# A change to a kernel

A Trainium2 kernel in raw Bass. Each change is traced through the code before it is run; then its result is given, and at the end why.

## The inputs

From the reference program:

~~~python
kernel_name = 'mk_flamingo_gated_d1_seqx_r4_f2d1d1'
~~~

The reference program's inputs, by name, type and shape:

~~~text
x: float32 [8, 512, 256]
ctx_1024: float32 [8, 1024, 256]
mask_BxSxS2_if1: int32 [8, 512, 1024]
g_xattn: float32 [1]
g_ffn: float32 [1]
L0_xattn_Wq: float32 [256, 256]
L0_xattn_bq: float32 [256]
L0_xattn_Wk: float32 [256, 256]
L0_xattn_bk: float32 [256]
L0_xattn_Wv: float32 [256, 256]
L0_xattn_bv: float32 [256]
L0_xattn_Wo: float32 [256, 256]
L0_xattn_bo: float32 [256]
L0_ffn_gate_w: float32 [8, 256]
L0_ffn_wi_gate: float32 [8, 1024, 256]
L0_ffn_wi_up: float32 [8, 1024, 256]
L0_ffn_wo: float32 [8, 256, 1024]
~~~

## The kernel

This version passes the check below. Parts that the changes do not touch are left out, as marked.

~~~python
from contextlib import ExitStack
import concourse.bass as bass
from concourse import mybir
F32 = mybir.dt.float32
F32R = mybir.dt.float32r
BF16 = mybir.dt.bfloat16
I32 = mybir.dt.int32
U32 = mybir.dt.uint32
ALU = mybir.AluOpType
ACT = mybir.ActivationFunctionType
AX_X = mybir.AxisListType.X
P = 128
# ... lines 13 to 16 left out
class Plan:
    def __init__(self, B, S, S2, D, E, F, H=16, topk=32):
        self.B, self.S, self.S2, self.D, self.E, self.F, self.H = B, S, S2, D, E, F, H
        self.DK = D // H
        self.HG = 4
        self.G = H // self.HG
        self.QT = S // P
        self.KB = S2 // P
        self.KD = D // P
        self.TERMS = 6
        self.KR = self.TERMS * self.DK
# ... lines 28 to 33 stand in the diff
        self.TOPK = topk
        self.ROUNDS = topk // 8
        self.CH = 24
        self.cut = [S2 * c // self.CH for c in range(self.CH + 1)]
        self.RA = 3
        self.NA = self.RA * self.CH
        self.NC = 8 + 8 * self.CH
        N = B * S
# ... lines 42 to 47 left out
def project(nc, pl, io, scr):
    QT, KB, KD, S, S2, D = pl.QT, pl.KB, pl.KD, pl.S, pl.S2, pl.D
    NH = S2 // 512
    with ExitStack() as ctx:
        sb = lambda name, shape, dt=F32: ctx.enter_context(nc.sbuf_tensor(name, shape, dt))
        psum = lambda name: ctx.enter_context(nc.psum_tensor(name, [P, 512], F32))
        sem = lambda name: ctx.enter_context(nc.semaphore(name))
# ... lines 55 to 58 left out
        ident = sb("p_ident", [P, P])
# ... lines 60 to 97 left out
        def _(sp):
# ... lines 99 to 102 left out
            sp.dma_start(bv[:], io["bv"].partition_broadcast(P)).then_inc(w_in, 16)
# ... lines 104 to 120 left out
            for u in range(2):
                sp.wait_ge(stored[u], 16 * STORES * (pl.B // 2))
        @block.gpsimd
        def _(pool):
            nc.gpsimd.memset(ident[:], 0.0).then_inc(id0, 1)
            nc.gpsimd.memset(vp[:], 0.0).then_inc(id0, 1)
            pool.wait_ge(id0, 2)
            nc.gpsimd.affine_select(out=ident[:], in_=ident[:], compare_op=ALU.not_equal, fill=1.0, base=0,
                                    pattern=[[-1, P]], channel_multiplier=1).then_inc(const_ready, 1)
            nc.gpsimd.memset(vp[:, :, :, :, pl.DK:pl.DK + 1], 1.0).then_inc(const_ready, 1)
            def load(n, u, first):
                if not first:
                    pool.wait_ge(xn_ready, n - 1)
                pool.dma_start(xin[:, u], io["x"][n].rearrange("(t p) d -> p t d", p=P)).then_inc(x_in[u], 16)
                if not first:
                    pool.wait_ge(a_full, (n - 1) * AF)
                pool.dma_start(ctxT[:, u], io["ctxT"][n].rearrange("(k p) s -> p k s", p=P)).then_inc(c_in[u], 16)
# ... lines 138 to 179 left out
        def _(act):
            act.wait_ge(w_in, 16 * 6)
            act.wait_ge(bqs_ready, 1)
            def batch(n, u, first):
# ... lines 184 to 194 left out
                for k in range(KD):
                    act.wait_ge(a_full, n * AF + f + 1)
                    nc.scalar.copy(xnT[:, k, :], ring_a[f % 4][:, 0:S]).then_inc(a_used, 1)
# ... lines 198 to 200 left out
                for m in range(KD):
                    act.wait_ge(a_full, n * AF + f + 1)
                    nc.scalar.activation(qf[:, u, m, :], ring_a[f % 4][:, 0:S], ACT.Identity,
                                         bias=bqs[:, m:m + 1], scale=float(pl.DK) ** -0.5).then_inc(a_used, 1)
# ... lines 205 to 207 left out
        def _(dve):
            dve.wait_ge(w_in, 16 * 6)
            nc.vector.tensor_scalar(bqs[:], bq[:], float(pl.DK) ** -0.5, None, ALU.mult).then_inc(bqs_ready, 1)
            dve.wait_ge(const_ready, 2)
            def batch(n, u, first):
                done = [0]
                def link(ins):
                    done[0] += 1
                    ins.then_inc(own, 1)
                    dve.wait_ge(own, done[0])
                dve.wait_ge(x_in[u], 16 if first else (n - u) * 8 + 16)
                for t in range(QT):
                    ins = nc.vector.bn_stats(stats[:, u, t, :], xin[:, u, t, :])
                link(ins)
                for t in range(QT):
                    ins = nc.vector.bn_aggr(mv[:, u, t, :], stats[:, u, t, :])
                link(ins)
                nc.vector.tensor_scalar(veps[:, u], mv[:, u, :, 1], LN_EPS, None, ALU.add).then_inc(ln_stats, 1)
                for f in range(VF):
# ... lines 227 to 229 left out
                    nc.vector.tensor_tensor(
# ... lines 231 to 233 left out
                        ALU.add).then_inc(v_used, 1)
# ... lines 235 to 238 left out
                for t in range(QT):
                    ins = nc.vector.tensor_scalar(xn[:, u, t, :], xin[:, u, t, :], mv[:, u, t, 0:1], rstd[:, u, t:t + 1],
                                                  ALU.subtract, ALU.mult)
                ins.then_inc(xn_ready, 1)
# ... lines 243 to 253 left out
            over(dve, pl.B, 2, batch)
def attend(nc, pl, io, scr, keep):
    G, TILES, KB, HG, DK, VW, KR, S, S2, QT = pl.G, pl.TILES, pl.KB, pl.HG, pl.DK, pl.VW, pl.KR, pl.S, pl.S2, pl.QT
    CH, NA, NC = pl.CH, pl.NA, pl.NC
    NT, NH = pl.ITER * TILES, pl.ITER * HG
    SHIFT = 3
    PAIRS = KB // 2
    FIRST = 9
    SCORES = 7
# ... lines 263 to 268 stand in the diff
        sb = lambda name, shape, dt=F32: ctx.enter_context(nc.sbuf_tensor(name, shape, dt))
        psum = lambda name, cols=512: ctx.enter_context(nc.psum_tensor(name, [P, cols], F32))
        sem = lambda name: ctx.enter_context(nc.semaphore(name))
        qs = sb("a_qs", [KR + SHIFT, 2, HG, S], BF16)
        ks = sb("a_ks", [KR + SHIFT, 2, HG, S2], BF16)
        vs = sb("a_vs", [P, 2, KB, HG * VW])
        ident = sb("a_ident", [P, P])
# ... lines 276 to 281 left out
        side = sb("a_side", [P, SIDES, S2], BF16)
        pT = sb("a_pT", [P, KB, S])
        cand = sb("a_cand", [P, 4, NC])
        top = sb("a_top", [P, 2, TILES, pl.TOPK])
        above = sb("a_above", [P, 2, TILES, 2])
        gone = sb("a_gone", [P, 2, 8 + NA])
        gone_two = sb("a_gone_two", [P, 2, 2 * CH])
        left = sb("a_left", [P, 2, 8 + NA])
        gap = sb("a_gap", [P, 8])
        next_under = sb("a_next_under", [P, 8])
        rest = sb("a_rest", [P, 2, QT])
        peak = sb("a_peak", [P, 2, QT, SHIFT], BF16)
# ... lines 294 to 303 stand in the diff
        ps_o = psum("a_ps_o")
        ps_u = psum("a_ps_u")
        ps_r = psum("a_ps_r")
        ps_c = psum("a_ps_c")
        set0 = sem("a_set0")
        consts = sem("a_consts")
        blank_ready = sem("a_blank_ready")
# ... lines 311 to 337 left out
        out_sb = sem("a_out_sb")
        out_turned = sem("a_out_turned")
# ... lines 340 to 342 left out
        summed = sem("a_summed")
# ... lines 344 to 352 left out
        def _(sp):
            mask_tiles = io["mask"].rearrange("b (t p) s -> (b t) p s", p=P)
            sp.wait_ge(blank_ready, 1)
            sp.wait_ge(consts, 1)
            for I in range(pl.ITER):
                u = I % 2
                if I >= 2:
                    sp.wait_ge(pv_done, 2 * HG * (I - 1))
                for dst, src, spans in ((ks, scr["k"][I], pl.k_spans), (qs, scr["q"][I], pl.q_spans)):
                    parts = src.rearrange("(r j) n -> r j n", j=HG)
                    for term, part, n in spans:
                        sp.dma_start(dst[term * DK:(term + n) * DK, u], parts[part * DK:(part + n) * DK]
                                     ).then_inc(loaded[u], 16)
                sp.dma_start(vs[:, u], scr["v"][I]).then_inc(loaded[u], 16)
                if I >= 2:
                    sp.wait_ge(mask_seen, I - 1)
                sp.dma_start(mask[:, u], mask_tiles[I]).then_inc(mask_in[u], 16)
                if I % 2 == 0:
                    sp.dma_start(scr["disp_z"][I // 2], blank[:]).then_inc(blanked, 16)
# ... lines 372 to 378 stand in the diff
                if T % TILES == 0:
                    pe.wait_ge(loaded[u], 16 * LOADS * (I // 2 + 1))
                if T:
                    pe.wait_ge(copied, T)
                for h in range(S2 // 512):
                    mm = nc.tensor.matmul(ps_s[:, h * 512:(h + 1) * 512], qs[0:KR, u, j, qt * P:(qt + 1) * P],
                                          ks[0:KR, u, j, h * 512:(h + 1) * 512], start=True, stop=True)
                mm.then_inc(scored, 1)
            def mark(H, n):
                u, j = H // HG % 2, H % HG
# ... lines 389 to 395 left out
                for i in range(2):
# ... lines 397 to 399 left out
                    for qt in range(QT):
                        nc.tensor.matmul(ps_e[:, i * S + qt * P:i * S + (qt + 1) * P], side[:, (QT * H + qt) % SIDES, keys],
                                         big[:], start=False, stop=False)
                    mm = nc.tensor.matmul(ps_e[:, i * S:(i + 1) * S], ks[:, u, j, keys], qs[:, u, j, :],
                                          start=False, stop=True)
                mm.then_inc(marked, 1)
            def count(T):
                I, i = T // TILES, T % TILES
                if i == 0 and I:
# ... lines 409 to 415 stand in the diff
            def turn_peak(H):
                pe.wait_ge(peaked, H + 1)
                if H:
                    pe.wait_ge(shifted, H)
                for qt in range(QT):
                    mm = nc.tensor.matmul(ps_r[KR:KR + SHIFT, qt * P:(qt + 1) * P], peak[:, H % 2, qt, :], identb[:],
                                          start=True, stop=True, tile_position=(0, KR))
                mm.then_inc(peak_turned, 1)
            def values(H, half):
                u, j = H // HG % 2, H % HG
                pe.wait_ge(expd, PAIRS * H + 2 * half + 2)
                if half == 0 and H:
                    pe.wait_ge(out_sb, H)
                for c in range(4):
                    k = 4 * half + c
                    mm = nc.tensor.matmul(ps_o[VW * c:VW * (c + 1), :], vs[:, u, k, VW * j:VW * (j + 1)], pT[:, k, :],
                                          start=(half == 0), stop=(half == 1), tile_position=(0, VW * c))
                mm.then_inc(pv_done, 1)
            def turn_out(H):
                pe.wait_ge(out_sb, H + 1)
# ... lines 436 to 440 left out
                mm.then_inc(out_turned, 1)
# ... lines 442 to 459 left out
        def _(act):
            def to_sides(T):
                act.wait_ge(under_set, T // QT * REST + T % QT - OWN + 1)
                if T >= SIDES:
                    act.wait_ge(marked, PAIRS * ((T - SIDES) // QT + 1))
                nc.scalar.activation(side[:, T % SIDES, :], sc[:, T % SCORES, :], ACT.Sign, bias=next_under[:, T % 8:T % 8 + 1],
                                     scale=-1.0).then_inc(sided[1], 1)
            def copy(T):
                act.wait_ge(scored, T + 1)
                if T >= SCORES:
                    act.wait_ge(*sided_by(T - SCORES))
                nc.scalar.copy(sc[:, T % SCORES, :], ps_s[:]).then_inc(copied, 1)
            def shift(H):
                u, j = H // HG % 2, H % HG
                act.wait_ge(peak_turned, H + 1)
                nc.scalar.copy(qs[KR:KR + SHIFT, u, j, :], ps_r[KR:KR + SHIFT, :]).then_inc(shifted, 1)
# ... lines 476 to 481 left out
            def take_out(H):
                act.wait_ge(pv_done, 2 * H + 2)
                if H >= 2:
                    act.wait_ge(out_turned, H - 1)
                nc.scalar.copy(outT[:, H % 2, :], ps_o[:]).then_inc(out_sb, 1)
            def count_mask(I):
                u = I % 2
                act.wait_ge(mask_in[u], 16 * (I // 2 + 1))
                if I:
                    act.wait_ge(mask_seen, I)
                nc.scalar.activation(sign[:], mask[:, u], ACT.Sign, accum_out=nonzero[:, I:I + 1]).then_inc(mask_seen, 1)
            def sum_counts(I):
# ... lines 494 to 500 stand in the diff
                if 0 <= s - 5 < NT and (s - 5) % QT >= OWN:
                    to_sides(s - 5)
                H, n = head_at(s, 7)
                if H is not None and n == 0:
                    shift(H)
                H, n = head_at(s, FIRST)
                if H is not None:
# ... lines 508 to 518 left out
        def _(dve):
            SLOTS = 8
            def chunks(T, n0, n1):
                c = cand[:, T % 4, :]
                for n in range(n0, n1):
                    ins = nc.vector.max(c[:, 8 + n:8 + n + 7 * CH + 1:CH], sc[:, T % SCORES, pl.cut[n]:pl.cut[n + 1]])
                if n1 == CH:
                    ins.then_inc(chunked, 1)
# ... lines 527 to 541 left out
            def round_of(T, r):
# ... lines 543 to 549 left out
                nc.vector.max(top[:, T // TILES % 2, T % TILES, 8 * r:8 * r + 8], src).then_inc(topped[r - 2], 1)
            def invert(H):
                dve.wait_ge(out_turned, H + 1)
                nc.vector.reciprocal(rden[:, H % 2, :], ps_u[:, 0:QT * VW].rearrange("p (t c) -> p t c", c=VW)[:, :, DK]
                                     ).then_inc(recip, 1)
            def normalise(H):
                I, j = H // HG, H % HG
                dve.wait_ge(recip, H + 1)
                nc.vector.tensor_tensor(attn[:, I // G * QT:(I // G + 1) * QT, (I % G * HG + j) * DK:(I % G * HG + j + 1) * DK],
                                        ps_u[:, 0:QT * VW].rearrange("p (t c) -> p t c", c=VW)[:, :, 0:DK],
                                        rden[:, H % 2, :].unsqueeze(2).broadcast_to([P, QT, DK]), ALU.mult
                                        ).then_inc(normed, 1)
            for s in range(END):
# ... lines 563 to 565 left out
                for p in range(SLOTS):
# ... lines 567 to 573 left out
                    if 0 <= T < NT:
                        if p == 0:
                            if T % TILES == 0 and T >= 2 * TILES:
                                dve.wait_ge(odd_set, T // TILES - 1)
# ... lines 578 to 589 left out
        def _(pool):
            nc.gpsimd.memset(ks[KR:KR + SHIFT], -1.0).then_inc(consts, 1)
            pool.wait_ge(consts, 1)
            nc.gpsimd.memset(onesb[:], 1.0).then_inc(consts, 1)
            nc.gpsimd.memset(floor[:], -FLOOR / P).then_inc(consts, 1)
            nc.gpsimd.memset(ident[:], 0.0).then_inc(set0, 1)
            nc.gpsimd.memset(row_of[:], 0.0).then_inc(set0, 1)
# ... lines 597 to 600 left out
                             ).then_inc(blank_ready, 1)
            nc.gpsimd.affine_select(out=ident[:], in_=ident[:], compare_op=ALU.not_equal, fill=1.0, base=0,
                                    pattern=[[-1, P]], channel_multiplier=1).then_inc(consts, 1)
            for c in range(P // VW):
                nc.gpsimd.affine_select(out=stack[:], in_=stack[:], compare_op=ALU.not_equal, fill=1.0, base=-VW * c,
                                        pattern=[[-1, VW]], channel_multiplier=1).then_inc(consts, 1)
# ... lines 607 to 614 stand in the diff
                    pool.wait_ge(marked, PAIRS * ((T - SIDES) // QT + 1))
                nc.gpsimd.tensor_scalar(side[:, T % SIDES, :], sc[:, T % SCORES, :],
                                        top[:, T // TILES % 2, T % TILES, pl.TOPK - 1:pl.TOPK], None, ALU.is_lt
                                        ).then_inc(sided[0], 1)
            def step_under(T):
                n = T // QT * REST + T % QT - OWN + 1
                pool.wait_ge(topped[1], T + 1)
                last = top[:, T // TILES % 2, T % TILES, pl.TOPK - 1:pl.TOPK]
                one = slice(T % 8, T % 8 + 1)
# ... lines 624 to 628 left out
            def sink_two(T):
# ... lines 630 to 634 left out
                nc.gpsimd.tensor_tensor(src, src, g, ALU.add).then_inc(sunk_two, 1)
            def sink(T):
# ... lines 637 to 641 left out
                nc.gpsimd.tensor_tensor(left[:, T % 2, :], src, g, ALU.add).then_inc(sunk, 1)
            def find_odd(I):
                m, v = top[:, I % 2], above[:, I % 2]
                last = m[:, :, pl.TOPK - 1:pl.TOPK]
# ... lines 646 to 648 left out
                nc.gpsimd.tensor_scalar(v, v, 0.0, None, ALU.is_gt).then_inc(odd_part, 1)
# ... lines 650 to 652 left out
            def cut_peaks(H):
                i = H % HG * QT
                first = top[:, H // HG % 2, i:i + QT, 0]
# ... lines 656 to 660 left out
                nc.gpsimd.tensor_copy(p1, first).then_inc(peak_part, 1)
                pool.wait_ge(peak_part, 3 * H + 1)
                nc.gpsimd.tensor_tensor(r, first, p1, ALU.subtract).then_inc(peak_part, 1)
# ... lines 664 to 667 left out
            for s in range(NT + 2):
# ... lines 669 to 675 left out
                elif T >= 0:
                    step_under(T)
                H, n = head_at(s, 3)
                if H is not None and n == 0:
                    cut_peaks(H)
                if T >= 0 and T % TILES == TILES - 1:
# ... lines 682 to 706 stand in the diff
        top = sb("g_top", [P, pl.TOPK])
# ... lines 708 to 731 stand in the diff
        probs = sem("g_probs")
# ... lines 733 to 832 stand in the diff
            count = [0]
            def link(ins):
                count[0] += 1
# ... lines 836 to 860 stand in the diff
                    dve.sem_clear(own)
# ... lines 862 to 876 stand in the diff
                dve.sem_inc(free, 1)
                link(V.max(top[:, 0:8], s[:]))
                V.tensor_scalar(nmax[:], top[:, 0:1], -1.0, None, ALU.mult).then_inc(topped, 1)
                for r in range(pl.ROUNDS):
# ... lines 881 to 909 stand in the diff
    CAP, K2 = pl.CAP, 2
    ROWS = E * K2 * CAP
    GB = 2
    GT = GB * QT
    NG = B // GB
    C = K2 * E
    attn, x1 = keep["attn"], keep["x1"]
    DX = pl.DX
    with ExitStack() as ctx:
        sb = lambda name, shape, dt=F32: ctx.enter_context(nc.sbuf_tensor(name, shape, dt))
        psum = lambda name, cols=512: ctx.enter_context(nc.psum_tensor(name, [P, cols], F32))
        sem = lambda name: ctx.enter_context(nc.semaphore(name))
# ... lines 922 to 928 left out
        ident = sb("r_ident", [P, P])
        upto = sb("r_upto", [P, P])
        ones = sb("r_ones", [P, P])
# ... lines 932 to 950 left out
        at = sb("r_at", [P, TT, K2])
        valid = sb("r_valid", [P, TT, K2])
        first = sb("r_first", [P, TT, K2])
# ... lines 954 to 963 left out
        made = sem("r_made")
# ... lines 965 to 989 left out
        def _(sp):
            sp.dma_start(wo[:], io["woT"].rearrange("(k p) n -> p k n", p=P)).then_inc(w_in, 16)
            sp.dma_start(gate[:], io["gateT"].rearrange("(k p) n -> p k n", p=P)).then_inc(w_in, 16)
            sp.dma_start(bo[:], io["bo"].partition_broadcast(P)).then_inc(w_in, 16)
            for i, name in enumerate(("g_xattn", "g_ffn")):
                sp.dma_start(g[:, i:i + 1], io[name][0].partition_broadcast(P)).then_inc(w_in, 16)
            def load(b, u, start):
                if not start:
                    sp.wait_ge(x1_done, QT * (b - 1))
                    keep_x1(b - 2)
                sp.dma_start(xin[:, u], io["x"][b].rearrange("(t p) d -> p t d", p=P)).then_inc(x_in[u], 16)
            def keep_x1(b):
                sp.dma_start(out[b].rearrange("(t p) d -> p t d", p=P), x1[:, bass.ds(b * QT, QT), :]).then_inc(x1_kept, 16)
# ... lines 1003 to 1006 left out
            sp.wait_ge(x1_kept, 16 * B)
        @block.gpsimd
        def _(pool):
            nc.gpsimd.memset(ident[:], 0.0).then_inc(made, 1)
            nc.gpsimd.memset(ones[:], 1.0).then_inc(made, 1)
# ... lines 1012 to 1016 left out
            nc.gpsimd.affine_select(out=ident[:], in_=ident[:], compare_op=ALU.not_equal, fill=1.0, base=0,
                                    pattern=[[-1, P]], channel_multiplier=1).then_inc(made, 1)
            nc.gpsimd.affine_select(out=upto[:], in_=ones[:], compare_op=ALU.is_ge, fill=0.0, base=0,
                                    pattern=[[1, P]], channel_multiplier=-1).then_inc(made, 1)
# ... lines 1021 to 1034 left out
        def _(pe):
# ... lines 1036 to 1078 left out
            def step(b, u, start):
                outputs(b, u, start)
                if not (start and b == 0):
                    logits(b - 1, 1 - u, start and b == 1)
                if b and b % GB == 0:
                    places(b // GB - 1)
# ... lines 1085 to 1098 left out
        def _(act):
            act.wait_ge(w_in, 16 * 5)
            nc.scalar.activation(tg[:], g[:], ACT.Tanh).then_inc(tanh_done, 1)
            def copies(b, u, start):
                for h in range(2):
                    act.wait_ge(a_turned, 2 * b + h + 1)
                    if not (start and b == 0):
                        act.wait_ge(o_full, 2 * b)
                    nc.scalar.copy(aT[:, 2 * h:2 * h + 2, :].rearrange("p t d -> p (t d)"), ps_a[h][:]).then_inc(a_sb, 1)
# ... lines 1108 to 1113 left out
            def step(b, u, start):
                copies(b, u, start)
                if not (start and b == 0):
                    turned(b - 1, 1 - u, start and b == 1)
                act.wait_ge(var_done, b + 1)
                nc.scalar.activation(std[:, u], veps[:, u], ACT.Sqrt).then_inc(std_done, 1)
                if b and b % GB == 0:
                    odds(b // GB - 1)
# ... lines 1122 to 1129 left out
        def _(dve):
            count = [0]
            def link(ins):
                count[0] += 1
                ins.then_inc(own, 1)
                dve.wait_ge(own, count[0])
            def residual(b, u, start):
# ... lines 1137 to 1142 left out
                for t in range(QT):
                    ins = nc.vector.bn_stats(stats[:, u, t, :], x1[:, b * QT + t, :])
                link(ins)
                nc.vector.bn_aggr(mv[:, u, 0, :], stats[:, u, 0, :]).then_inc(x1_done, QT)
                for t in range(1, QT):
                    ins = nc.vector.bn_aggr(mv[:, u, t, :], stats[:, u, t, :])
                link(ins)
                nc.vector.tensor_scalar(veps[:, u], mv[:, u, :, 1], LN_EPS, None, ALU.add).then_inc(var_done, 1)
            def choose(b, u, start):
# ... lines 1152 to 1154 left out
                for t in range(1, QT):
                    ins = nc.vector.max(order[:, u, t, :], logit[:, u, t, :])
                link(ins)
                for t in range(QT):
                    ins = nc.vector.max_index(index[:, u, t, :], order[:, u, t, :], logit[:, u, t, :])
# ... lines 1160 to 1162 left out
            def norm(b, u, start):
                dve.wait_ge(std_done, b + 1)
                link(nc.vector.reciprocal(rstd[:, u], std[:, u]))
                for t in range(QT):
                    ins = nc.vector.tensor_scalar(xn[:, b * QT + t, 0:D], x1[:, b * QT + t, :], mv[:, u, t, 0:1],
                                                  rstd[:, u, t:t + 1], ALU.subtract, ALU.mult)
                ins.then_inc(xn_done, 1)
            def step(b, u, start):
                if not (start and b == 0):
                    dve.wait_ge(own, count[0])
                    nc.vector.sem_clear(own)
                count[0] = 0
                dve.wait_ge(x_in[u], 16 if start else (b - u) * 8 + 16)
                residual(b, u, start)
                if not (start and b == 0):
                    choose(b - 1, 1 - u, start and b == 1)
                if b and b % GB == 0:
                    mark(b // GB - 1)
                norm(b, u, start)
                if b and b % GB == 0:
                    slots(b // GB - 1)
            def mark(g):
# ... lines 1185 to 1187 left out
                for k in range(K2):
                    ins = nc.vector.tensor_tensor(onehot[:, n, k, :], lane[:].unsqueeze(1).broadcast_to([P, GT, E]),
# ... lines 1190 to 1222 left out
            V = nc.vector
            mark(NG - 1)
            slots(NG - 1)
def experts(nc, pl, io, scr, out):
    D, E, F, KD, CAP = pl.D, pl.E, pl.F, pl.KD, pl.CAP
# ... lines 1228 to 1233 left out
    PART = KD * F // PIECES
    assert CAP % P == 0 and FB >= PIECES + 2
    with ExitStack() as ctx:
        sb = lambda name, shape, dt=F32: ctx.enter_context(nc.sbuf_tensor(name, shape, dt))
        psum = lambda name, cols=512: ctx.enter_context(nc.psum_tensor(name, [P, cols], F32))
        sem = lambda name: ctx.enter_context(nc.semaphore(name))
        ident = sb("e_ident", [P, P])
# ... lines 1241 to 1273 left out
        def _(pool):
            nc.gpsimd.memset(ident[:], 0.0).then_inc(id0, 1)
            pool.wait_ge(id0, 1)
            nc.gpsimd.affine_select(out=ident[:], in_=ident[:], compare_op=ALU.not_equal, fill=1.0, base=0,
                                    pattern=[[-1, P]], channel_multiplier=1).then_inc(ident_ready, 1)
# ... lines 1279 to 1317 left out
        def _(pe):
# ... lines 1319 to 1335 left out
            def up(C, s, u, start):
                pe.wait_ge(x_cut, C + 1)
                for f in range(FB):
# ... lines 1339 to 1341 left out
                    for i in range(2):
                        part = [slice(k * F + f * P, k * F + (f + 1) * P) for k in range(KD)]
# ... lines 1344 to 1347 left out
            def down(C, s, u, start):
# ... lines 1349 to 1351 left out
                for r in range(RT):
                    rows = slice(r * P, (r + 1) * P)
# ... lines 1354 to 1399 left out
        def _(dve):
# ... lines 1401 to 1416 left out
            def cut_weight(e, u, n, i):
                part = slice(i * PART, (i + 1) * PART)
# ... lines 1419 to 1422 left out
            def expert(e, u, start, last=False):
                for c in range(NCH):
# ... lines 1425 to 1430 left out
                    for f in range(FB):
# ... lines 1432 to 1435 left out
                        nc.vector.scalar_tensor_tensor(out=sg[:, f % 2, :], in0=th[:, f % 2, :], scalar=1.0,
                                                       in1=ps_gu[f % 4][:, 0:R], op0=ALU.add, op1=ALU.mult).then_inc(sg_done, 1)
# ... lines 1438 to 1444 left out
                        nc.vector.scalar_tensor_tensor(out=h[:, f % 2, :], in0=sg[:, f % 2, :], scalar=0.5,
                                                       in1=ps_gu[f % 4][:, R:2 * R], op0=ALU.mult, op1=ALU.mult).then_inc(h_done, 1)
# ... lines 1447 to 1463 left out
def build(nc, io, out):
    B, S, D = io["x"].shape
    S2 = io["ctxT"].shape[2]
    E, _, F = io["wgT"].shape
    pl = Plan(B, S, S2, D, E, F)
    dram = lambda name, shape, dt=F32: nc.dram_tensor(name, shape, dt, kind="Internal").ap()
    scr = {
# ... lines 1471 to 1475 left out
    project(nc, pl, io, scr)
    scr["q"] = scr["q"].rearrange("b g r n -> (b g) r n")
    scr["k"] = scr["k"].rearrange("b g r n -> (b g) r n")
    scr["v"] = scr["v"].rearrange("b g p k c -> (b g) p (k c)")
    with ExitStack() as ctx:
        sb = lambda name, shape, dt=F32: ctx.enter_context(nc.sbuf_tensor(name, shape, dt))
        keep = {}
# ... lines 1483 to 1489 stand in the diff
            scr["disp_z"] = flat.rearrange("(i p n) -> i p n", i=pl.ITER // 2, p=P)
            attend(nc, pl, io, scr, keep)
            repair(nc, pl, io, scr, keep)
            route(nc, pl, io, scr, out, keep)
        R = 2 * P if (2 * pl.CAP) % (2 * P) == 0 else P
        scr["disp_c"] = scr["disp"].rearrange("(c r) d -> c r d", r=R)
        experts(nc, pl, io, scr, out)
def lay_out(inputs):
    import numpy as _np
    a = {k: _np.asarray(v) for k, v in inputs.items()}
    H, HG = 16, 4
    D = a["x"].shape[2]
    DK = D // H
# ... lines 1503 to 1523 left out
def kernel(**inputs):
# ... lines 1525 to 1529 left out
    arrays, io = {}, {}
    for name, a in lay_out(inputs).items():
        arrays[f"in_{name}"] = a
        io[name] = nc.dram_tensor(f"in_{name}", a.shape, _mybir.dt.from_np(a.dtype), kind="ExternalInput").ap()
# ... lines 1534 to 1538 left out
~~~

## The check

Each version is built for the chip and then run in the instruction-level simulator with its race detector on. The run must end, and the outputs must be finite and agree with the reference within bounds. A version can fail by a data race, a semaphore race, a deadlock, NaN or inf, wrong values, a read of memory that it has not written, or a refusal by the build. The simulator fills memory that was never written with NaN and refuses most reads of bytes that still belong to an earlier tile. The race detector takes semaphore waits and drains, with what follows from them, as order. Queue order serves between TensorE's matmuls and transposes, except in the row-tile case below; on another engine it does not order a compute instruction's write after an earlier compute instruction's read, whatever the distance. It also counts as data races, when nothing orders them, two engines on one PSUM bank and 32-partition quadrant, reads included; two matmuls from different row tiles of one tiling mode into one bank and quadrant; and two Pool instructions in which different Q7 cores both read or both write the same 16 partitions, the cores being counted from each operand's start partition. A wait on an engine's compute instruction covers its earlier compute instructions. Most reads of SBUF or PSUM bytes last written under another tensor's name are refused, padding included.

## Change 1, to the kernel above

~~~diff
--- before.py
+++ after.py
@@ -28,6 +28,8 @@
         self.q_spans = [(0, 0, 1), (1, 0, 1), (2, 0, 1), (3, 1, 1), (4, 1, 1), (5, 2, 1)]
         self.k_spans = [(0, 0, 3), (3, 0, 2), (5, 0, 1)]
         self.VW = 32
+        self.QUADS = 4
+        self.QR = P // self.QUADS
         self.TILES = self.QT * self.HG
         self.ITER = B * self.G
         self.TT = B * self.QT
@@ -263,6 +265,7 @@
     OWN = 1
     REST = QT - OWN
     SIDES = 12
+    QUADS = pl.QUADS
     END = NT + 15
     assert pl.TT == pl.ITER and QT == 4 and PAIRS == QT and KB == 8
     with ExitStack() as ctx:
@@ -294,10 +297,10 @@
         outT = sb("a_outT", [P, 2, S])
         blank = sb("a_blank", [P, scr["disp_z"].shape[2]])
         rden = sb("a_rden", [P, 2, QT])
-        row_of = sb("a_row_of", [P, TILES, TILES], BF16)
+        row_of = sb("a_row_of", [P, TILES * QUADS * TILES], BF16)
         mask = sb("a_mask", [P, 2, S2], I32)
         sign = sb("a_sign", [P, S2], BF16)
-        counts = sb("a_counts", [TILES, 512])
+        counts = sb("a_counts", [QUADS * TILES, 512])
         attn, lows, nonzero, odd = keep["attn"], keep["lows"], keep["nonzero"], keep["odd"]
         ps_s = psum("a_ps_s", S2)
         ps_e = psum("a_ps_e", S2)
@@ -372,7 +375,7 @@
             sp.wait_ge(blanked, 16 * (pl.ITER // 2))
         @block.tensor
         def _(pe):
-            pe.wait_ge(consts, 10 + TILES)
+            pe.wait_ge(consts, 10 + QUADS)
             def scores(T):
                 I, j, qt = T // TILES, T % TILES // QT, T % QT
                 u = I % 2
@@ -409,7 +412,7 @@
                     pe.wait_ge(summed, I)
                 pe.wait_ge(*sided_by(T))
                 for h in range(S2 // 512):
-                    mm = nc.tensor.matmul(ps_c[0:TILES, :], row_of[:, i, :], side[:, T % SIDES, h * 512:(h + 1) * 512],
+                    mm = nc.tensor.matmul(ps_c[0:QUADS * TILES, :], row_of[:, i * QUADS * TILES:(i + 1) * QUADS * TILES], side[:, T % SIDES, h * 512:(h + 1) * 512],
                                           start=(i == 0 and h == 0), stop=(i == TILES - 1 and h == S2 // 512 - 1))
                 if i == TILES - 1:
                     mm.then_inc(counted, 1)
@@ -494,7 +497,7 @@
                 act.wait_ge(counted, I + 1)
                 if I:
                     act.wait_ge(summed, I)
-                nc.scalar.activation(counts[:], ps_c[0:TILES, :], ACT.Copy, accum_out=lows[:, I:I + 1]).then_inc(summed, 1)
+                nc.scalar.activation(counts[:], ps_c[0:QUADS * TILES, :], ACT.Copy, accum_out=lows[:, I:I + 1]).then_inc(summed, 1)
             for s in range(-1, END):
                 if s + 1 < NT:
                     copy(s + 1)
@@ -607,8 +610,10 @@
                 pool.wait_ge(consts, 5 + c)
             nc.gpsimd.tensor_scalar(big[:], ident[:], -FLOOR, None, ALU.mult).then_inc(consts, 1)
             nc.gpsimd.tensor_copy(identb[:], ident[:]).then_inc(consts, 1)
-            for i in range(TILES):
-                nc.gpsimd.memset(row_of[:, i, i:i + 1], 1.0).then_inc(consts, 1)
+            for c in range(QUADS):
+                pool.wait_ge(consts, 10 + c)
+                ends = (c * TILES, c * TILES + (TILES - 1) * (QUADS * TILES + 1) + 1)
+                nc.gpsimd.memset(row_of[pl.QR * c:pl.QR * (c + 1), ends[0]:ends[1]:QUADS * TILES + 1], 1.0).then_inc(consts, 1)
             def to_sides(T):
                 pool.wait_ge(topped[1], T + 1)
                 if T >= SIDES:
@@ -682,25 +687,30 @@
                     find_odd(T // TILES)
 def repair(nc, pl, io, scr, keep):
     G, TILES, KB, HG, DK, VW, KR, S2, QT = pl.G, pl.TILES, pl.KB, pl.HG, pl.DK, pl.VW, pl.KR, pl.S2, pl.QT
+    QUADS, QR = pl.QUADS, pl.QR
     NT = pl.ITER * TILES
+    KU = 3 * DK
     attn, lows, nonzero, odd = keep["attn"], keep["lows"], keep["nonzero"], keep["odd"]
     with ExitStack() as ctx:
         sb = lambda name, shape, dt=F32: ctx.enter_context(nc.sbuf_tensor(name, shape, dt))
         psum = lambda name, cols=512: ctx.enter_context(nc.psum_tensor(name, [P, cols], F32))
         sem = lambda name: ctx.enter_context(nc.semaphore(name))
-        ones = sb("g_ones", [P, 1])
+        blocks = sb("g_blocks", [P, P])
         ident = sb("g_ident", [P, P])
-        countdown = sb("g_countdown", [1, NT])
-        flat = sb("g_flat", [1, TILES, pl.ITER])
-        bad = sb("g_bad", [1, NT])
-        mask_bad = sb("g_mask_bad", [1, pl.TT])
-        number = sb("g_number", [1, 1])
-        eight = sb("g_eight", [1, 8])
+        spread = sb("g_spread", [KU, KR], BF16)
+        countup = sb("g_countup", [P, NT])
+        flat = sb("g_flat", [P, TILES, pl.ITER])
+        bad = sb("g_bad", [P, NT])
+        mask_bad = sb("g_mask_bad", [P, pl.TT])
+        number = sb("g_number", [P, 1])
+        eight = sb("g_eight", [P, 8])
+        most = sb("g_most", [1, 8])
         total = sb("g_total", [1, 1], I32)
-        flagged_tiles = sb("g_flagged", [1, NT + 1], I32)
-        q = sb("g_q", [KR, P], BF16)
-        k = sb("g_k", [KR, S2], BF16)
-        v = sb("g_v", [P, KB, VW])
+        flagged_tiles = sb("g_flagged", [P, NT + 1], I32)
+        qu = sb("g_qu", [KU, QUADS, QR], BF16)
+        q = sb("g_q", [KR, QUADS * QR], BF16)
+        k = sb("g_k", [KR, QUADS, S2], BF16)
+        v = sb("g_v", [P, QUADS, KB, VW])
         mask = sb("g_mask", [P, S2], I32)
         s = sb("g_s", [P, S2])
         work = sb("g_work", [P, S2])
@@ -708,24 +718,30 @@
         nmax = sb("g_nmax", [P, 1])
         ex = sb("g_ex", [P, S2])
         exT = sb("g_exT", [P, S2])
-        outT = sb("g_outT", [VW, P])
         rden = sb("g_rden", [P, 1])
         ps_s = psum("g_ps_s", S2)
         ps_t = [psum(f"g_ps_t{i}") for i in range(2)]
-        ps_o = psum("g_ps_o", P)
-        ps_u = psum("g_ps_u", VW)
+        ps_o = psum("g_ps_o")
+        ps_q = psum("g_ps_q")
+        zeroed = sem("g_zeroed")
+        flat_zeroed = sem("g_flat_zeroed")
         made = sem("g_made")
         own = sem("g_own")
         cleared = sem("g_cleared")
         again = sem("g_again")
         sums_ready = sem("g_sums_ready")
+        number_ready = sem("g_number_ready")
+        number_turned = sem("g_number_turned")
         flags_ready = sem("g_flags_ready")
         free = sem("g_free")
         v_free = sem("g_v_free")
         in_v = sem("g_in_v")
         in_flat = sem("g_in_flat")
-        in_pe = sem("g_in_pe")
-        in_dve = sem("g_in_dve")
+        in_q = sem("g_in_q")
+        in_k = sem("g_in_k")
+        in_mask = sem("g_in_mask")
+        q_spread = sem("g_q_spread")
+        q_sb = sem("g_q_sb")
         scored = sem("g_scored")
         topped = sem("g_topped")
         expd = sem("g_expd")
@@ -733,100 +749,129 @@
         turned = sem("g_turned")
         turned_sb = sem("g_turned_sb")
         out_ready = sem("g_out_ready")
-        out_sb = sem("g_out_sb")
-        out_turned = sem("g_out_turned")
         block = ctx.enter_context(nc.Block())
+        rows_of = [slice(QR * c, QR * (c + 1)) for c in range(QUADS)]
         def number_of(eng):
             eng.wait_ge(flags_ready, 1)
             return eng.value_load(total[0:1, 0:1], min_val=0, max_val=NT)
-        def tile_at(eng, i):
-            tile = eng.value_load(flagged_tiles[0:1, bass.ds(i, 1)], min_val=0, max_val=NT - 1)
-            return tile // TILES, tile % QT, tile % TILES // QT
+        def tile_at(eng, i, c):
+            return eng.value_load(flagged_tiles[QR * c:QR * c + 1, bass.ds(i + 1, 1)], min_val=0, max_val=NT - 1)
         def flagged(eng, body):
             n = number_of(eng)
             with eng.If(n > 0):
                 with eng.Fori(0, n) as i:
-                    body(*tile_at(eng, i + 1))
+                    body(i)
         def flagged_in_turn(eng, first, then, last):
             n = number_of(eng)
             with eng.If(n > 0):
-                first(*tile_at(eng, 1))
+                first(0)
                 with eng.If(n > 1):
                     with eng.Fori(1, n) as i:
-                        then(tile_at(eng, i + 1), tile_at(eng, i))
-                last(*tile_at(eng, n))
+                        then(i, i - 1)
+                last(n - 1)
         def take(eng, signal, n=1):
             eng.wait_ge(signal, n)
             eng.sem_clear(signal)
         @block.gpsimd
         def _(pool):
-            nc.gpsimd.memset(ident[:], 0.0).then_inc(made, 1)
-            nc.gpsimd.memset(ones[:], 1.0).then_inc(made, 1)
-            pool.wait_ge(made, 2)
+            nc.gpsimd.memset(flat[:], 0.0).then_inc(flat_zeroed, 1)
+            nc.gpsimd.memset(blocks[:], 0.0).then_inc(zeroed, 1)
+            nc.gpsimd.memset(ident[:], 0.0).then_inc(zeroed, 1)
+            pool.wait_ge(zeroed, 2)
+            for c, rows in enumerate(rows_of):
+                if c:
+                    pool.wait_ge(made, c)
+                nc.gpsimd.memset(blocks[rows, rows], 1.0).then_inc(made, 1)
+            pool.wait_ge(made, QUADS)
             nc.gpsimd.affine_select(out=ident[:], in_=ident[:], compare_op=ALU.not_equal, fill=1.0, base=0,
                                     pattern=[[-1, P]], channel_multiplier=1).then_inc(made, 1)
-            nc.gpsimd.iota(countdown[:], pattern=[[-1, NT]], base=NT, channel_multiplier=0,
+            nc.gpsimd.iota(countup[:], pattern=[[1, NT]], base=1, channel_multiplier=0,
                            allow_small_or_imprecise_dtypes=True).then_inc(made, 1)
-            def tile(I, t, j):
+            pool.wait_ge(made, QUADS + 2)
+            for term, part, n in pl.q_spans:
+                nc.gpsimd.tensor_copy(spread[:, term * DK:(term + n) * DK], ident[0:KU, part * DK:(part + n) * DK]
+                                      ).then_inc(made, 1)
+            def clear(i):
                 take(pool, again)
                 nc.gpsimd.memset(s[:], NEG).then_inc(cleared, 1)
-            flagged(pool, tile)
+            flagged(pool, clear)
         @block.sync
         def _(sp):
-            sp.dma_start(flat[:], lows[:]).then_inc(in_flat, 16)
-            def tile(I, t, j):
+            sp.wait_ge(flat_zeroed, 1)
+            for c in range(QUADS):
+                sp.dma_start(flat[QR * c:QR * c + 1], lows[c * TILES:(c + 1) * TILES, :]).then_inc(in_flat, 16)
+            def load(i):
                 take(sp, free)
-                for term, part, n in pl.q_spans:
-                    sp.dma_start(q[term * DK:(term + n) * DK, :],
-                                 scr["q"].rearrange("i (r j) n -> i r j n", j=HG)[I, part * DK:(part + n) * DK, j, bass.ds(t * P, P)]
-                                 ).then_inc(in_pe, 16)
-                for term, part, n in pl.k_spans:
-                    sp.dma_start(k[term * DK:(term + n) * DK, :],
-                                 scr["k"].rearrange("i (r j) n -> i r j n", j=HG)[I, part * DK:(part + n) * DK, j, :]
-                                 ).then_inc(in_pe, 16)
-                sp.dma_start(mask[:], io["mask"].rearrange("b (t p) s -> (b t) p s", p=P)[(I // G) * QT + t]
-                             ).then_inc(in_dve, 16)
-            flagged(sp, tile)
+                for c in range(QUADS):
+                    tile = tile_at(sp, i, c)
+                    I, t, j = tile // TILES, tile % QT, tile % TILES // QT
+                    sp.dma_start(qu[:, c, :], scr["q"].rearrange("i (r j) n -> i r j n", j=HG)[I, :, j, bass.ds(t * P + QR * c, QR)]
+                                 ).then_inc(in_q, 16)
+                    for term, part, n in pl.k_spans:
+                        sp.dma_start(k[term * DK:(term + n) * DK, c, :],
+                                     scr["k"].rearrange("i (r j) n -> i r j n", j=HG)[I, part * DK:(part + n) * DK, j, :]
+                                     ).then_inc(in_k, 16)
+                    sp.dma_start(mask[rows_of[c]], io["mask"].rearrange("b (t p) s -> (b t) p s", p=P)
+                                 [(I // G) * QT + t, QR * c:QR * (c + 1), :]).then_inc(in_mask, 16)
+            flagged(sp, load)
         @block.tensor
         def _(pe):
-            pe.wait_ge(made, 3)
-            nc.tensor.matmul(ps_t[0][0:1, 0:NT], ones[:], odd[:], start=True, stop=True).then_inc(sums_ready, 1)
-            nc.tensor.matmul(ps_t[1][0:1, 0:pl.TT], ones[:], nonzero[:], start=True, stop=True).then_inc(sums_ready, 1)
-            def scores(I, t, j):
-                take(pe, in_pe, 16 * (len(pl.q_spans) + len(pl.k_spans)))
+            pe.wait_ge(made, QUADS + 2 + len(pl.q_spans))
+            nc.tensor.matmul(ps_t[0][:, 0:NT], blocks[:], odd[:], start=True, stop=True).then_inc(sums_ready, 1)
+            nc.tensor.matmul(ps_t[1][:, 0:pl.TT], blocks[:], nonzero[:], start=True, stop=True).then_inc(sums_ready, 1)
+            pe.wait_ge(number_ready, 1)
+            nc.tensor.matmul(ps_o[0:1, 0:P], number[:], ident[:], start=True, stop=True).then_inc(number_turned, 1)
+            def scores(i):
+                take(pe, in_q, 16 * QUADS)
+                nc.tensor.matmul(ps_q[0:KR, 0:P], spread[:], qu[:].rearrange("r c n -> r (c n)"), start=True, stop=True
+                                 ).then_inc(q_spread, 1)
+                take(pe, q_sb)
+                take(pe, in_k, 16 * QUADS * len(pl.k_spans))
                 for h in range(S2 // 512):
-                    mm = nc.tensor.matmul(ps_s[:, h * 512:(h + 1) * 512], q[:], k[:, h * 512:(h + 1) * 512],
-                                          start=True, stop=True)
+                    for c in range(QUADS):
+                        mm = nc.tensor.matmul(ps_s[rows_of[c], h * 512:(h + 1) * 512], q[:, rows_of[c]],
+                                              k[:, c, h * 512:(h + 1) * 512], start=True, stop=True, tile_position=(0, QR * c))
                 mm.then_inc(scored, 1)
-            def values(I, t, j):
+            def values(i):
                 take(pe, probs)
                 for c in range(KB):
                     mm = nc.tensor.transpose(ps_t[c // 4][:, c % 4 * P:(c % 4 + 1) * P], ex[:, c * P:(c + 1) * P], ident[:])
                 mm.then_inc(turned, 1)
                 take(pe, turned_sb, 2)
-                take(pe, in_v, 16)
+                take(pe, in_v, 16 * QUADS)
                 for c in range(KB):
-                    mm = nc.tensor.matmul(ps_o[0:VW, :], v[:, c, :], exT[:, c * P:(c + 1) * P],
+                    mm = nc.tensor.matmul(ps_o[:, 0:QUADS * VW], exT[:, c * P:(c + 1) * P], v[:, :, c, :],
                                           start=(c == 0), stop=(c == KB - 1))
                 mm.then_inc(out_ready, 1)
-                take(pe, out_sb)
-                nc.tensor.transpose(ps_u[:, 0:VW], outT[:], ident[0:VW, 0:VW]).then_inc(out_turned, 1)
-            def step(tile, ahead):
-                scores(*tile)
-                values(*ahead)
+            def step(i, ahead):
+                scores(i)
+                values(ahead)
             flagged_in_turn(pe, scores, step, values)
         @block.scalar
         def _(act):
-            def tile(I, t, j):
+            def take_q(i):
+                take(act, q_spread)
+                nc.scalar.copy(q[:], ps_q[0:KR, 0:P]).then_inc(q_sb, 1)
+            def exps(i):
                 take(act, topped)
                 nc.scalar.activation(ex[:], s[:], ACT.Exp, bias=nmax[:]).then_inc(expd, 1)
                 take(act, v_free)
-                act.dma_start(v[:], scr["v"].rearrange("i p (k h c) -> i p k h c", k=KB, h=HG)[I, :, :, j, :]
-                              ).then_inc(in_v, 16)
+                for c in range(QUADS):
+                    tile = tile_at(act, i, c)
+                    act.dma_start(v[:, c], scr["v"].rearrange("i p (k h c) -> i p k h c", k=KB, h=HG)
+                                  [tile // TILES, :, :, tile % TILES // QT, :]).then_inc(in_v, 16)
+            def copies(i):
                 take(act, turned)
                 for h in range(2):
                     nc.scalar.copy(exT[:, h * 512:(h + 1) * 512], ps_t[h][:]).then_inc(turned_sb, 1)
-            flagged(act, tile)
+            def step(i, ahead):
+                exps(ahead)
+                take_q(i)
+                copies(ahead)
+            def last(i):
+                exps(i)
+                copies(i)
+            flagged_in_turn(act, take_q, step, last)
         @block.vector
         def _(dve):
             V = nc.vector
@@ -836,25 +881,27 @@
                 ins.then_inc(own, 1)
                 dve.wait_ge(own, count[0])
             dve.wait_ge(sums_ready, 2)
-            link(V.tensor_scalar(mask_bad[:], ps_t[1][0:1, 0:pl.TT], float(P * S2), None, ALU.not_equal))
-            dve.wait_ge(in_flat, 16)
+            link(V.tensor_scalar(mask_bad[:], ps_t[1][:, 0:pl.TT], float(QR * S2), None, ALU.not_equal))
+            dve.wait_ge(in_flat, 16 * QUADS)
             of_tile = bad[:].rearrange("p (i j t) -> p j t i", j=HG, t=QT)
             sums = flat[:].rearrange("p (j t) i -> p j t i", t=QT)
             half = 1
-            for h, right in ((slice(0, half), P * (S2 - pl.TOPK)), (slice(half, QT), P * (S2 - 2 * pl.TOPK))):
+            for h, right in ((slice(0, half), QR * (S2 - pl.TOPK)), (slice(half, QT), QR * (S2 - 2 * pl.TOPK))):
                 ins = V.tensor_scalar(of_tile[:, :, h], sums[:, :, h], float(right), None, ALU.not_equal)
             link(ins)
-            link(V.scalar_tensor_tensor(out=bad[:], in0=ps_t[0][0:1, 0:NT], scalar=0.0, in1=bad[:], op0=ALU.is_gt,
+            link(V.scalar_tensor_tensor(out=bad[:], in0=ps_t[0][:, 0:NT], scalar=0.0, in1=bad[:], op0=ALU.is_gt,
                                         op1=ALU.max))
-            by_mask = mask_bad[:].rearrange("p (b t) -> p b t", t=QT).unsqueeze(2).broadcast_to([1, pl.B, HG, QT])
+            by_mask = mask_bad[:].rearrange("p (b t) -> p b t", t=QT).unsqueeze(2).broadcast_to([P, pl.B, HG, QT])
             for g in range(G):
                 part = bad[:].rearrange("p (b g j t) -> p b g j t", g=G, t=QT, j=HG)[:, :, g]
                 ins = V.tensor_tensor(part, part, by_mask, ALU.max)
             link(ins)
-            link(V.tensor_reduce(number[:], bad[:], AX_X, ALU.add))
-            link(V.tensor_copy(total[:], number[:]))
-            dve.wait_ge(made, 4)
-            link(V.tensor_tensor(bad[:], bad[:], countdown[:], ALU.mult))
+            V.tensor_reduce(number[:], bad[:], AX_X, ALU.add).then_inc(number_ready, 1)
+            dve.wait_ge(made, QUADS + 2)
+            link(V.tensor_tensor(bad[:], bad[:], countup[:], ALU.mult))
+            dve.wait_ge(number_turned, 1)
+            link(V.max(most[:], ps_o[0:1, 0:P]))
+            link(V.tensor_copy(total[:], most[0:1, 0:1]))
             n = dve.value_load(total[0:1, 0:1], min_val=0, max_val=NT)
             with dve.If(n > 0):
                 with dve.Fori(0, (n + 7) // 8) as i:
@@ -862,15 +909,15 @@
                     count[0] = 0
                     link(V.max(eight[:], bad[:]))
                     link(V.match_replace(bad[:], eight[:], bad[:], -1.0))
-                    link(V.tensor_scalar(flagged_tiles[:, bass.ds(i * 8 + 1, 8)], eight[:], -1.0, float(NT), ALU.mult, ALU.add))
+                    link(V.tensor_scalar(flagged_tiles[:, bass.ds(i * 8 + 1, 8)], eight[:], 1.0, -1.0, ALU.max, ALU.add))
             dve.sem_inc(free, 1)
             dve.sem_inc(v_free, 1)
             dve.sem_inc(again, 1)
             dve.sem_clear(own)
             dve.sem_inc(flags_ready, 1)
-            def select(I, t, j, ahead=None):
+            def select(i, ahead=None):
                 count[0] = 0
-                take(dve, in_dve, 16)
+                take(dve, in_mask, 16 * QUADS)
                 take(dve, cleared)
                 take(dve, scored)
                 link(V.copy_predicated(s[:], mask[:], ps_s[:]))
@@ -881,29 +928,29 @@
                     if r:
                         link(V.max(top[:, 8 * r:8 * r + 8], work[:]))
                     if r == pl.ROUNDS - 1 and ahead is not None:
-                        take_out()
+                        normalise(ahead)
                     link(V.match_replace(work[:], top[:, 8 * r:8 * r + 8], work[:] if r else s[:], TAKEN))
-                if ahead is not None:
-                    normalise(*ahead)
                 take(dve, expd)
                 dve.sem_inc(again, 1)
                 V.scalar_tensor_tensor(out=ex[:], in0=work[:], scalar=TAKEN / 2, in1=ex[:], op0=ALU.is_lt, op1=ALU.mult
                                        ).then_inc(probs, 1)
                 dve.sem_clear(own)
-            def take_out():
+            def normalise(i):
                 take(dve, out_ready)
                 dve.sem_inc(v_free, 1)
-                V.tensor_copy(outT[:], ps_o[0:VW, :]).then_inc(out_sb, 1)
-            def normalise(I, t, j):
-                take(dve, out_turned)
-                link(V.reciprocal(rden[:], ps_u[:, DK:DK + 1]))
-                link(V.tensor_scalar(attn[:, (I // G) * QT + t, bass.ds((I % G) * (HG * DK) + j * DK, DK)], ps_u[:, 0:DK], rden[:], None, ALU.mult))
-            def step(tile, ahead):
-                select(*tile, ahead)
-            def finish(I, t, j):
+                link(V.reciprocal(rden[:], ps_o[:, DK:DK + 1]))
+                for c in range(QUADS):
+                    tile = tile_at(dve, i, c)
+                    rows = rows_of[c]
+                    ins = V.tensor_scalar(attn[rows, (tile // (G * TILES)) * QT + tile % QT,
+                                               bass.ds((tile // QT % (G * HG)) * DK, DK)],
+                                          ps_o[rows, VW * c:VW * c + DK], rden[rows, :], None, ALU.mult)
+                link(ins)
+            def step(i, ahead):
+                select(i, ahead)
+            def finish(i):
                 count[0] = 0
-                take_out()
-                normalise(I, t, j)
+                normalise(i)
             flagged_in_turn(dve, select, step, finish)
 def route(nc, pl, io, scr, out, keep):
     B, QT, TT, D, E, KD = pl.B, pl.QT, pl.TT, pl.D, pl.E, pl.KD
@@ -1483,7 +1530,7 @@
         with ExitStack() as inner:
             keep["attn"] = inner.enter_context(nc.sbuf_tensor("attn", [P, pl.TT, D], F32))
             keep["x1"] = keep["attn"]
-            keep["lows"] = inner.enter_context(nc.sbuf_tensor("lows", [pl.TILES, pl.ITER], F32))
+            keep["lows"] = inner.enter_context(nc.sbuf_tensor("lows", [pl.QUADS * pl.TILES, pl.ITER], F32))
             keep["odd"] = inner.enter_context(nc.sbuf_tensor("odd", [P, pl.ITER * pl.TILES], F32))
             keep["nonzero"] = inner.enter_context(nc.sbuf_tensor("nonzero", [P, pl.TT], F32))
             flat = scr["disp"].rearrange("r d -> (r d)")
~~~

### Trace

1. The diff, in order.
- Plan: QUADS=4, QR=32.
- attend: `row_of` becomes [P, TILES*QUADS*TILES] BF16; TILES=QT*HG=16, so 1024 columns. `counts` becomes [64,512].
- PE start wait goes from `10 + TILES` to `10 + QUADS`.
- `ps_c[0:64]` written by count, read by sum_counts into `lows` (now [64, ITER]).
- Pool: sixteen memsets become four strided ones with waits.
- repair: rewritten around four 32-row strips; new buffers blocks, spread, countup, most, qu, ps_q; new semaphores; `ps_u`, `outT`, `out_sb`, `out_turned` removed.

2. row_of. For c, columns start at 16c and step 65, sixteen of them: i*65+16c = i*64 + 16c + i. The slice for tile i is `i*64:(i+1)*64`, so column 16c+i is one on rows 32c..32c+31. Output row 16c+i of `ps_c` therefore sums strip c of tile i. The end is 16c+15*65+1 = 16c+976; for c=3, 1024, in bounds. BF16 64 columns are even. Zeroing is `memset(row_of[:], 0.0)` before; its completion is within the set0 waits in lines left out (the old code needed the same order).

3. consts. Increments: ks memset 1, onesb 2, floor 3, ident 4, then four stacks 5..8, big 9, identb 10. Printed `pool.wait_ge(consts, 5 + c)` fits. Then `wait_ge(consts, 10 + c)`: c=0 needs 10, met by identb; c=1 needs 11. Each increments one, total 14 = 10 + QUADS. Are these waits ambiguous? They are cumulative on one engine and the count equals every earlier increment, so each threshold needs all. The memsets touch disjoint partitions 32c, whose Q7 cores, counted from the operand's start, may differ; the waits serialise them.

4. count's PE output: M=64 in bank ps_c, K=128. The first matmul has start at i=0,h=0, its zero region covering two quadrants; others accumulate. sum_counts reads after `counted`, and PE waits `summed` at the next I. `counts[:]` [64,512] matches. accum_out `lows[:, I:I+1]` has 64 partitions. Good.

5. Pool in repair. flat memset, blocks, ident; `zeroed` 2 covers the flat memset too. Is each memset pair conflicting? Different buffers. Blocks memsets wait made c, closing at 4. Then affine_select on ident made 5, iota made 6, wait 6. The affine_select and the iota share no buffer. Spread copies: three to six `q_spans` copies (six entries), reading ident[0:48]; KU=3*DK. D: VW=32 and DK+1 columns fit VW; KR = 6*DK and KR+3 ≤128. `tile_position=(0, KR)` in turn_peak makes KR a multiple of 32, so DK=16 and KR=96, KU=48. Reads by the six copies go to ident partitions 0..47, writes to spread partitions 0..47 at distinct columns: same cores on the same partitions. spread: q = spread.T @ qu, [96,128], with output row term*16+d taking part row: matches q_spans.

6. Are Pool's memset of `s` and `clear` sound? `take(pool, again)`; unchanged. `sem_clear` on again: the next increment in dve comes after `take(dve, cleared)`, which follows the clear.

7. flat. The DMA loads `flat[32c:32c+1]` (one row of 16*ITER) from `lows[16c:16c+16, :]`. Waiting `flat_zeroed` orders zero before writes. Rows other than 0,32,64,96 hold zero, so `bad` is true there (0 != right). What consumes those rows? `number` per partition is NT on them by tensor_reduce. Then `most = max(ps_o[0:1, 0:P])` would be NT always, if the other rows count. Question: does that flag everything?8. Yes: rows 1..31 of each strip give `bad`=1 everywhere, so `number`=NT there, and `most` = NT. The loops run NT times on every engine. Unused entries become max(0,1)-1 = 0, tile 0, which is recomputed to the same values. This costs time, not values. It also means that the whole repair body executes.

9. The DVE preamble, neighbour by neighbour. `mask_bad`, the `of_tile` pair, the `bad` scalar_tensor_tensor and `by_mask` are linked: each increments `own` and DVE waits. Then:
`V.tensor_reduce(number[:], bad[:], AX_X, ALU.add).then_inc(number_ready, 1)`
`dve.wait_ge(made, QUADS + 2)`
`link(V.tensor_tensor(bad[:], bad[:], countup[:], ALU.mult))`
The removed form was `link(V.tensor_reduce(...))`, whose link waited on `own`. Question: what orders the write of `bad` after the reduce's read of `bad`?
- The wait on `made` is met by Pool's sixth increment, the iota; Pool's part follows from nothing in this reduce.
- `number_ready` is waited on only by PE.
- `dve.wait_ge(number_turned, 1)`, which would carry the reduce's completion back, stands after the multiply.
- The multiply's `own` wait comes after its issue.
So the read of all 128 rows by NT of `bad` and its overwriting are ordered by the DVE queue alone. The check states that off TensorE the queue does not order a write after an earlier read. The Trainium skill's VectorE page likewise says that its DRAIN is a start-to-start gap, not a data-visibility fence, and that a same-engine read-after-write is not made safe by it. This runs once, before any branch, on every schedule.

10. Remaining places, briefly.
- PE `number_turned` matmul waits `number_ready`; it writes `ps_o`, read by `V.max`, and the later values matmul follows `flags_ready`. Closed.
- `scores`: four column tiles (0,32c) into different quadrants of one bank; the same row tile, K=96. Output partitions match. Closed.
- `ps_q` is read by ACT after `q_spread`, and PE takes `q_sb` before the next. `q` is rewritten by ACT at i+1 after `q_spread` of i+1, which PE issues after the scores of i. The next load of `qu` and `k` waits for `free`, given by DVE after `scored`. Closed.
- ACT order in step: exps(i-1), take_q(i), copies(i-1). PE order: scores(i), needing q_sb from take_q(i), then values(i-1), needing probs, which needs expd from exps(i-1). DVE's `select(i-1)` waits expd, then gives probs. exps(i-1) first waits `topped` from select(i-1), which needs scores(i-1). No cycle. `v_free` for i-1 comes from normalise(i-2) within select(i-1), before `expd` is taken, and ACT's exps gives expd before taking v_free. Closed.
- normalise: four tensor_scalar writes to `attn` strips with DVE-loaded indices; partitions 32c on in, out and `rden`, one quadrant each. Only PSUM plus a [32,1] SBUF scalar. Closed.
- `ps_o[:, 0:128]` as fp32 fits one bank; the `v[:, :, c, :]` moving operand has 4x32 columns. Closed.
- PSUM: ps_s 2 banks, ps_t 2, ps_o 1, ps_q 1, six of eight.

11. Weighing. The flag count of step 8 is waste only, and the deadlock paths of step 10 close. The unlinked reduce in step 9 leaves a write-after-read on `bad` with no semaphore between, certain on every schedule and met in the repair preamble before the loops. The forecast is a data race on `bad`.

Verdict before the run: it fails with a data race (chance of passing: 6 in 100).

### Result

The version passed the check. It also gave the right result on a Trainium2 chip.

## Why change 1 passed

A near version failed with a data race:

~~~text
RaceCondition: Serialization hazard (Pool instruction with Q7 core 2 writing SBUF partitions 32-47 then Pool instruction with Q7 core 0 writing SBUF partitions 32-47): the earlier instruction is Pool instruction #41 and engine Pool is only synchronized with Pool instructions through #38 when the current instruction issues; two Q7 cores both reading, or both writing, the same 16 SBUF partitions at the same time can corrupt data and hang the Pool engine (seen on trn2 hardware). Make the Pool engine wait for the earlier instruction's completion before it issues the current one.
Earlier instruction:
[cut]
~~~

From that version to this one:

~~~diff
--- before.py
+++ after.py
@@ -612,4 +612,5 @@
             nc.gpsimd.tensor_copy(identb[:], ident[:]).then_inc(consts, 1)
             for c in range(QUADS):
+                pool.wait_ge(consts, 10 + c)
                 ends = (c * TILES, c * TILES + (TILES - 1) * (QUADS * TILES + 1) + 1)
                 nc.gpsimd.memset(row_of[pl.QR * c:pl.QR * (c + 1), ends[0]:ends[1]:QUADS * TILES + 1], 1.0).then_inc(consts, 1)
@@ -778,6 +779,9 @@
             nc.gpsimd.memset(ident[:], 0.0).then_inc(zeroed, 1)
             pool.wait_ge(zeroed, 2)
-            for rows in rows_of:
+            for c, rows in enumerate(rows_of):
+                if c:
+                    pool.wait_ge(made, c)
                 nc.gpsimd.memset(blocks[rows, rows], 1.0).then_inc(made, 1)
+            pool.wait_ge(made, QUADS)
             nc.gpsimd.affine_select(out=ident[:], in_=ident[:], compare_op=ALU.not_equal, fill=1.0, base=0,
                                     pattern=[[-1, P]], channel_multiplier=1).then_inc(made, 1)
~~~

The easiest break is on Pool, where cores are counted from each operand's start partition. `tensor_copy(identb[:], ident[:])` starts at partition 0, so core 2 writes partitions 32-47. The strided `memset(row_of[pl.QR * c:...])` at c=1 starts at 32, so core 0 writes them. `pool.wait_ge(consts, 10 + c)` at c=0 needs 10, the increment of `identb`, and so also covers `big` before any strip memset.

The near version lacked that wait. Its message, core 2 then core 0 on 32-47, fits a full-height write followed by a strip at 32, likely `identb` or `big` before the c=1 memset; it names no source line.

In `repair`, `pool.wait_ge(made, QUADS)` prevents the reverse order, core 0 of the strip at 32 and then core 2 of `affine_select` on `ident`. No message shows that pair. `pool.wait_ge(zeroed, 2)`, already present, covers the full-height memsets before the first strip.

The rule comes from the message.

The `bad` pair on DVE ran clean. No printed semaphore orders it, and the printed lines do not show why the detector accepted it.

The trace in hindsight. Step 9 made the forecast: it took the reduce's read of `bad` and the multiply's write as an unordered pair. Its reading of the semaphores holds: `made` comes from Pool, and `number_turned` is awaited after the multiply. It assumed that the stated queue rule reaches this pair, an in-place multiply that re-reads the bytes it writes; the run contradicts that, and the printed code does not explain it. The cited page measures stale reads after a write, not a write after a read, so it did not support harm here.

Step 3 reached the right waits but gave the wrong partners: the four strips are disjoint, and the danger lies between a full-height Pool write and a strip. Comparing operand starts of `identb[:]` and `row_of[32:64]` would have shown this. Step 5 likewise closed the `blocks` waits without naming `affine_select` as the access they protect. Its tests, "Different buffers" and "share no buffer", do not settle this hazard, which the message states by partitions and not by bytes; those full-height pairs are safe because their operands all start at partition 0, so the same core serves the same partitions. "Three to six" copies is six. Step 8's count of NT follows from the printed lines and costs only time.

To carry over. When Pool instructions change from full-height operands to partition strips, compare each one's start partitions with those of every earlier Pool instruction that Pool is not yet synchronized with, not just the one before it, and check for a completion wait or an explicit drain wherever different cores would both read, or both write, the same 16 partitions.
